# A change to a kernel

A Trainium2 kernel in raw Bass. Each change is traced through the code before it is run; then its result is given, and at the end why.

## The inputs

From the reference program:

~~~python
kernel_name = 'mk_decoder_postln_d2_seqx_r4_b11fa6'
~~~

The reference program's inputs, by name, type and shape:

~~~text
x: float32 [8, 512, 256]
ctx_1024: float32 [8, 512, 256]
mask_BxSxS2_bk1: bool [8, 512, 512]
L0_attn_norm_weight: float32 [256]
L0_attn_router_w: float32 [8, 256]
L0_attn_router_b: float32 [8]
L0_attn_w_hg: float32 [8, 512, 256]
L0_attn_w_out: float32 [8, 256, 256]
L0_xattn_Wq: float32 [256, 256]
L0_xattn_bq: float32 [256]
L0_xattn_Wk: float32 [256, 256]
L0_xattn_bk: float32 [256]
L0_xattn_Wv: float32 [256, 256]
L0_xattn_bv: float32 [256]
L0_xattn_Wo: float32 [256, 256]
L0_xattn_bo: float32 [256]
L0_ffn_Wr: float32 [256, 8]
L0_ffn_norm_w: float32 [8, 256]
L0_ffn_Wg: float32 [8, 256, 512]
L0_ffn_Wu: float32 [8, 256, 512]
L0_ffn_Wd: float32 [8, 512, 256]
L0_ffn_f_norm: float32 [256]
L0_ffn_fWg: float32 [256, 128]
L0_ffn_fWu: float32 [256, 128]
L0_ffn_fWd: float32 [128, 256]
L1_attn_Wq: float32 [256, 64]
L1_attn_Wk: float32 [256, 64]
L1_attn_Wv: float32 [256, 64]
L1_attn_Wo: float32 [64, 256]
L1_attn_bo: float32 [256]
L1_attn_Wg: float32 [256, 1]
L1_attn_bg: float32 [1]
L1_attn_decay_param: float32 [1]
L1_xattn_Wq: float32 [256, 256]
L1_xattn_bq: float32 [256]
L1_xattn_Wk: float32 [256, 256]
L1_xattn_bk: float32 [256]
L1_xattn_Wv: float32 [256, 256]
L1_xattn_bv: float32 [256]
L1_xattn_Wo: float32 [256, 256]
L1_xattn_bo: float32 [256]
L1_ffn_gate_w: float32 [256, 8]
L1_ffn_gate_b: float32 [8]
L1_ffn_expert_w: float32 [8, 256, 256]
L1_ffn_expert_b: float32 [8, 256]
~~~

## The kernel

This version passes the check below. Parts that the changes do not touch are left out, as marked.

~~~python
import math
from contextlib import ExitStack
import concourse.bass as bass
from concourse import mybir
F32 = mybir.dt.float32
BF16 = mybir.dt.bfloat16
U8 = mybir.dt.uint8
U32 = mybir.dt.uint32
ALU = mybir.AluOpType
ACT = mybir.ActivationFunctionType
AX = mybir.AxisListType
P = 128
B = 8
S = 512
D = 256
T = S // P
DH = D // P
# ... lines 18 to 25 left out
    def sb(self, name, shape, dt=F32):
        return self.ctx.enter_context(self.nc.sbuf_tensor(f"{self.stage}_{name}", shape, dt))
# ... lines 28 to 34 left out
def apart(eng, past):
    eng.sem_inc(past, 1)
def wait(eng, sem, count):
    if not isinstance(count, int) or count > 0:
        eng.wait_ge(sem, count)
# ... lines 40 to 54 left out
def stage_front(nc, a, late):
# ... lines 56 to 59 left out
    with ExitStack() as ctx:
# ... lines 61 to 71 left out
        ident = r.sb("ident", [P, P])
        small = r.sb("small", [P, 3 * B * T])
        ssq, msq = (small[:, i * B * T:(i + 1) * B * T].rearrange("p (b t) -> p b t", t=T) for i in range(2))
        st6, mv = r.sb("st6", [P, T, 6]), r.sb("mv", [P, T, 2])
# ... lines 76 to 96 left out
        x_in, v = ([late[:, 5888 + (2 * i + u) * 1024:5888 + (2 * i + u + 1) * 1024].rearrange("p (t d) -> p t d", d=D)
# ... lines 98 to 103 left out
        ps_t, ps_h, ps_g = (r.ps(n, [P, DH, S]) for n in ("ps_t", "ps_h", "ps_g"))
# ... lines 105 to 117 left out
        xn_up, t_up, xnT_up, hg_up, sig_up, g_up, val_up, h_up, o_up, z_up, steps, var_up, rstd_up, x1_up = (r.sem(n) for n in
            ("xn_up", "t_up", "xnT_up", "hg_up", "sig_up", "g_up", "val_up", "h_up", "o_up", "z_up", "steps", "var_up", "rstd_up", "x1_up"))
# ... lines 120 to 127 left out
        def _(sp):
# ... lines 129 to 142 left out
            def rows(b):
                sp.wait_ge(x1_st[b % 2], 16 * (b // 2 + 1))
                wait(sp, pt_up, b - 1)
                sp.dma_start(x_in[b % 2], tok(a["x1"][b])).then_inc(x_in_ld[b % 2], 16)
# ... lines 147 to 184 left out
        def _(pool):
            pool.memset(mhalf, -0.5).then_inc(const_up, 1)
            pool.memset(ident[:, :], 0.0).then_inc(const_up, 1)
            pool.memset(sel, 1.0).then_inc(const_up, 1)
            pool.wait_ge(const_up, 3)
            pool.affine_select(out=ident[:, :], in_=ident[:, :], compare_op=ALU.not_equal, fill=1.0, base=0,
# ... lines 191 to 205 left out
        def _(act):
            def turned(b):
                act.wait_ge(t_up, b + 1)
                wait(act, hg_up, b - 1)
                for k in range(DH):
                    ins = act.activation(xnT[b % 2][:, k, :], ps_t[:, k, :], ACT.Copy, scale=nw[:, k:k + 1])
                ins.then_inc(xnT_up, 1)
            def sigmoids(b):
# ... lines 214 to 217 left out
                act.activation(keep[b % 2], ps_g[:, :, :], ACT.Sigmoid, scale=-1.0).then_inc(sig_up, 1)
            def rows_turned(b):
                act.wait_ge(pt_up, b + 1)
                wait(act, q_up, b - 1)
                act.activation(xT[b % 2], ps_t[:, :, :], ACT.Copy).then_inc(xT_up, 1)
            def high(b, n):
# ... lines 224 to 226 left out
                for h_ in range(DH):
                    kw = dict(scale=SC, bias=bqs[:, h_:h_ + 1]) if n == 0 else dict(bias=bk[:, h_:h_ + 1])
# ... lines 229 to 264 left out
        def _(dve):
            def normalize(b):
                dve.wait_ge(inv_up, b + 1)
                wait(dve, t_up, b - 1)
# ... lines 269 to 296 left out
            def variance(b):
                dve.wait_ge(steps, 2 * b + 1)
                apart(dve, past_dve)
                for t in range(T):
                    ins = dve.bn_aggr(mv[:, t, :], st6[:, t, :])
                ins.then_inc(steps, 1)
                dve.wait_ge(steps, 2 * b + 2)
                dve.tensor_scalar(ve, mv[:, :, 1], 1e-5, None, ALU.add).then_inc(var_up, 1)
            def finish(b):
                dve.wait_ge(rstd_up, b + 1)
                wait(dve, x1_st[b % 2], 16 * (b // 2))
                for t in range(T):
                    ins = dve.tensor_scalar(x1[b % 2][:, t, :], z[:, t, :], mv[:, t, 0:1], rstd[:, t:t + 1], ALU.subtract, ALU.mult)
                ins.then_inc(x1_up, 1)
            def rest(b, n):
                dve.wait_ge(high_up, 2 * b + 2 - n)
                dve.tensor_tensor(full[n][b % 2], full[n][b % 2], parts[n][b % 2][:, 0, :, :], ALU.subtract).then_inc(rest_up, 1)
            def low(b, n):
                dve.wait_ge(mid_up, 2 * b + 2 - n)
                dve.tensor_tensor(parts[n][b % 2][:, 2, :, :], full[n][b % 2], parts[n][b % 2][:, 1, :, :], ALU.subtract).then_inc(low_up, 1)
# ... lines 317 to 322 left out
            dve.tensor_reduce(mask, ident[:, :].rearrange("p (e k) -> p k e", e=E), AX.X, ALU.add).then_inc(soft_v, 1)
# ... lines 324 to 354 left out
            for b in range(B + 1):
# ... lines 356 to 369 left out
                if b >= 1:
                    finish(b - 1)
# ... lines 372 to 379 left out
        def _(pe):
            def turn(b):
                pe.wait_ge(xn_up, b + 1)
                wait(pe, xnT_up, b)
                for k in range(DH):
                    for t in range(T):
                        ins = pe.transpose(ps_t[:, k, t * P:(t + 1) * P], xn[b % 2][:, t, k * P:(k + 1) * P], ident[:, :])
                ins.then_inc(t_up, 1)
# ... lines 388 to 408 left out
            def turn_rows(b):
# ... lines 410 to 413 left out
                for k in range(DH):
                    for t in range(T):
                        ins = pe.transpose(ps_t[:, k, t * P:(t + 1) * P], x_in[b % 2][:, t, k * P:(k + 1) * P], ident[:, :])
# ... lines 417 to 448 left out
            for k in range(DH):
                ins = pe.transpose(ps_mean[:, k, :], mean[:, k * P:(k + 1) * P], ident[0:B, 0:B])
# ... lines 451 to 457 left out
            pe.transpose(ps_small[0:E, 1, 0:B], pr[:, :], ident[0:B, 0:B]).then_inc(soft_t, 1)
# ... lines 459 to 495 left out
class Later:
    def __init__(self, nc, ctx, room):
        sb = self.carve(room)
        self.ident, self.mhalf = sb([P, P]), sb([P, T])
# ... lines 500 to 508 left out
        self.bq, self.bk, self.bv = (sb([P, DH]) for _ in range(3))
        self.bqw, self.bvw = sb([P, DH, P]), sb([P, DH, P])
        self.g_bias, self.cq_w, self.cq_b = sb([P, DH]), sb([P, DH, 2]), sb([P, 1])
        self.v_bias, self.bo = sb([P, D]), sb([P, D])
        self.ew, self.eb = sb([P, DH, E, D]), sb([E, D])
        self.gw, self.gb = sb([P, DH, E]), sb([P, E])
    def carve(self, room):
        at = [0]
        def sb(shape):
            n = math.prod(shape[1:])
            piece = room[0:shape[0], at[0]:at[0] + n]
            at[0] += n
            if len(shape) == 3:
                return piece.rearrange("p (a b) -> p a b", b=shape[2])
            if len(shape) == 4:
                return piece.rearrange("p (a b c) -> p a b c", b=shape[2], c=shape[3])
            return piece
        return sb
    def experts(self, room):
        sb = self.carve(room)
        self.wg, self.wu = ([sb([P, DH, F]) for _ in range(2)] for _ in range(2))
        self.wd, self.nw = [sb([P, F // P, D]) for _ in range(2)], [sb([P, DH]) for _ in range(2)]
    def load_expert(self, sp, a, m, done):
        e, w = m % E, m % 2
        sp.dma_start(self.wg[w][:, :, :], a["L0_ffn_Wg"][e].rearrange("(h p) f -> p h f", p=P)).then_inc(done, 16)
        sp.dma_start(self.wu[w][:, :, :], a["L0_ffn_Wu"][e].rearrange("(h p) f -> p h f", p=P)).then_inc(done, 16)
        sp.dma_start(self.wd[w][:, :, :], a["L0_ffn_Wd"][e].rearrange("(h p) n -> p h n", p=P)).then_inc(done, 16)
        sp.dma_start(self.nw[w][:, :], a["L0_ffn_norm_wP"][e]).then_inc(done, 16)
def stage_attend_route(nc, a, route_w, route_i, route_s, early, late, k):
    HU = H0 // 2
    N = B * H0
    NP = 4
    DROP = S - int(S * 0.9)
    ROUNDS = -(-DROP // 8)
# ... lines 543 to 554 stand in the diff
        vm = r.sb("vm", [P, T, 2, QH, 2 * DK])
        oT = r.sb("oT", [P, 2, S])
        wo = r.sb("wo", [P, 2, D])
        bo = r.sb("bo", [P, D])
# ... lines 559 to 573 stand in the diff
        sel = r.sb("sel", [P, T + 1, E], BF16)
        lg, ex, pos, place, ap_, far, half, one, two = (r.sb(n, [P, T, E]) for n in
            ("lg", "ex", "pos", "place", "ap", "far", "half", "one", "two"))
        pr, rep = r.sb("pr", [P, T, 2 * E]), r.sb("rep", [P, T, 2 * E])
        t8 = r.sb("t8", [P, T, 8])
        mx, sm, rs, top, tot, wab, wcd, ovf, nov = (small[:, 13 + i, :] for i in range(9))
        pf = r.sb("pf", [P, 2, T])
        pi = [r.sb(f"pi{u}", [P, 2, T], U32) for u in range(2)]
        fT = [probs[j // 2][:, 2 * (j % 2):2 * (j % 2) + 2, :] for j in range(4)]
        act_f = [probs[2][:, u, :] for u in range(2)]
        fw = probs[2][:, 2, :].rearrange("p (i h f) -> p i h f", h=DH, f=FF)
        fwd = probs[2][:, 3, 0:D]
        turned = [early[:, (16 + i) * 2 * DH * P:(17 + i) * 2 * DH * P].rearrange("p (h t q) -> p h t q", h=DH, q=P) for i in range(3)]
        fo = [probs[3][:, 2 * u:2 * u + 2, :].rearrange("p j (t d) -> p (j t) d", d=D) for u in range(2)]
        ps_s = [r.ps(f"ps_s{j}", [P, 2, S]) for j in range(2)]
        ps_t = [r.ps(f"ps_t{j}", [P, S]) for j in range(2)]
        ps_v = r.ps("ps_v", [P, S])
        ps_m = r.ps("ps_m", [P, S])
        ps_x = ps_m[:, :].rearrange("p (h t q) -> p h t q", h=DH, q=P)
        ps_x7 = ps_v[:, :].rearrange("p (h t q) -> p h t q", h=DH, q=P)
        ps_l = ps_m[:, 0:2 * E].rearrange("p (t e) -> p t e", e=E)
        ps_p = ps_m[:, 0:(T + 1) * E].rearrange("p (t e) -> p t e", e=E)
        c_ld, const_up, pad_up = r.sem("c_ld"), r.sem("const_up"), r.sem("pad_up")
        past_dve, past_pool, past_pe = (r.sem(n) for n in ("past_dve", "past_pool", "past_pe"))
        qk_ld, v_ld = [r.sem(f"qk_ld{u}") for u in range(2)], r.sem("v_ld")
        x_ld, x2_st = [r.sem(f"x_ld{u}") for u in range(2)], [r.sem(f"x2_st{u}") for u in range(2)]
        s_up, max_up, exp_up, rinv_up, norm_up, t_up = (r.sem(n) for n in
            ("s_up", "max_up", "exp_up", "rinv_up", "norm_up", "t_up"))
        copied = [r.sem(f"copied{t}") for t in range(T)]
        sums_up, left_up, kept_up, vm_up, first_up, vals_up, oT_up, y_up, add_up = (r.sem(n) for n in
            ("sums_up", "left_up", "kept_up", "vm_up", "first_up", "vals_up", "oT_up", "y_up", "add_up"))
        pick, found, xb_up, ln, scale_up, root_up, rms_up, fin_up = (r.sem(n) for n in
            ("pick", "found", "xb_up", "ln", "scale_up", "root_up", "rms_up", "fin_up"))
        xt_up, xsT_up, xT_st, lg_up, lg_v, soft_v, soft_s, link_v, sel_up, pos_up, pos_v, ind_up = (r.sem(n) for n in
            ("xt_up", "xsT_up", "xT_st", "lg_up", "lg_v", "soft_v", "soft_s", "link_v", "sel_up", "pos_up", "pos_v", "ind_up"))
        sent = [r.sem(f"sent{u}") for u in range(2)]
        fn_ld, fn_up, fn_st, f_ld, fT_ld = r.sem("fn_ld"), r.sem("fn_up"), r.sem("fn_st"), r.sem("f_ld"), [r.sem(f"fT_ld{j}") for j in range(4)]
# ... lines 611 to 614 left out
        def place_of(n):
            return n // H0, n // HU % 2, n % HU, n // HU
        def copy_tile(eng, n, t):
            h, m = n % HU, n - 2
            if not 0 <= m < N or ((h, t) in BY_VECTOR) != (eng is nc.vector):
                return
            g, hp = m // HU, m % HU
            if hp % QH == 0:
                wait(eng, first_up if hp < QH else vals_up, g - 1)
            eng.wait_ge(t_up, 4 * m + t + 1)
            dst, src, out = probT[g % 2][:, hp, t, :], ps_t[t % 2][:, :], colsum[g % 2][:, t, hp:hp + 1]
# ... lines 626 to 633 left out
        def _(sp):
# ... lines 635 to 641 left out
            def rows(b):
# ... lines 643 to 645 left out
                sp.dma_start(x_in[b % 2][:, :, :], tok(a["x1"][b])).then_inc(x_ld[b % 2], 16)
            def store_rows(b):
                sp.wait_ge(fin_up, b + 1)
                sp.dma_start(tok(a["x2"][b]), x_in[b % 2][:, :, :]).then_inc(x2_st[b % 2], 16)
            def store_turned(b, i, src):
                sp.wait_ge(xsT_up, 2 * b + i + 1)
                sp.dma_start(a["xT"][b, :, :, 2 * i * P:2 * (i + 1) * P], src[:, :, :, :].rearrange("p h t q -> p h (t q)")).then_inc(xT_st, 16)
            def load_turned(c):
                sp.wait_ge(xT_st, 32 * c + 32)
# ... lines 655 to 660 left out
            for i, n in enumerate(("fWg", "fWu")):
                sp.dma_start(xsT[:, i, :, :], a[f"L0_ffn_{n}"].rearrange("(h p) f -> p h f", p=P)).then_inc(fn_ld, 16)
# ... lines 663 to 667 left out
            for b in range(B):
# ... lines 669 to 674 left out
                if b == 0:
                    sp.wait_ge(fn_up, 2 * DH)
                    sp.dma_start(a["fw"], xsT[:, :, :, :].rearrange("p i h f -> p (i h f)")).then_inc(fn_st, 16)
                if b >= 2:
                    store_turned(b - 2, 0, xsT)
                    store_turned(b - 2, 1, xsT)
# ... lines 681 to 687 left out
            sp.wait_ge(t_up, 4 * N)
            sp.wait_ge(fn_st, 16)
# ... lines 690 to 697 left out
            store_turned(B - 2, 0, xsT)
# ... lines 699 to 737 left out
        @block.gpsimd
        def _(pool):
            pool.memset(sel[:, T, :], 0.0).then_inc(pad_up, 1)
            pool.memset(pr[:, :, :], -1.0).then_inc(pad_up, 1)
            pool.memset(carry[:, :], 0.0).then_inc(pad_up, 1)
            pool.memset(mhalf[:, :], -0.5).then_inc(const_up, 1)
            pool.memset(ident[:, :], 0.0).then_inc(const_up, 1)
            pool.memset(probs[3][:, 0, 0:P], 1.0).then_inc(const_up, 1)
            pool.memset(ones[:, :], 1.0).then_inc(const_up, 1)
            pool.iota(base_i[:, :], pattern=[[S, E]], base=1, channel_multiplier=0).then_inc(const_up, 1)
            pool.wait_ge(const_up, 5)
            pool.affine_select(out=ident[:, :], in_=ident[:, :], compare_op=ALU.not_equal, fill=1.0, base=0,
                               pattern=[[-1, P]], channel_multiplier=1).then_inc(const_up, 1)
            pool.affine_select(out=probs[3][:, 0, 0:P], in_=probs[3][:, 0, 0:P], compare_op=ALU.is_gt, fill=0.0, base=0,
                               pattern=[[1, P]], channel_multiplier=-1).then_inc(const_up, 1)
            pool.tensor_copy(base[:, :], base_i[:, :]).then_inc(const_up, 1)
            pool.wait_ge(const_up, 8)
            pool.tensor_copy(before[:, :], probs[3][:, 0, 0:P]).then_inc(const_up, 1)
            pool.memset(vm[:, :, :, :, :], 0.0).then_inc(pad_up, 1)
            def scatter(b, i):
                n, t = i // T, i % T
                if i == 0:
                    pool.wait_ge(ind_up, b + 1)
                    pool.wait_ge(fin_up, b + 1)
                    apart(pool, past_pool)
                pool.indirect_dma_start(out=a["buf"], out_offset=bass.IndirectOffsetOnAxis(ap=pi[b % 2][:, n, t:t + 1], axis=0),
                                        in_=x_in[b % 2][:, t, :], in_offset=None, bounds_check=E * CAP - 1,
                                        oob_is_err=False).then_inc(sent[b % 2], 16)
            def root(b):
                pool.wait_ge(ln, 3 * b + 3)
                pool.tensor_tensor(scale[:, :], ve[:, :], mhalf[:, :], ALU.pow).then_inc(scale_up, 1)
            def mean_square(b):
                pool.tensor_tensor(rstd[:, :], vr[:, :], mhalf[:, :], ALU.pow).then_inc(root_up, 1)
                pool.wait_ge(scale_up, b + 1)
# ... lines 772 to 783 stand in the diff
                    pool.wait_ge(c_ld, 48)
                pool.wait_ge(x_ld[b % 2], 16 * (b // 2 + 1))
                x = x_in[b % 2]
                pool.tensor_tensor(x[:, :, :], x[:, :, :], row(bo[:, :]).to_broadcast([P, T, D]), ALU.add).then_inc(xb_up, 1)
            for n in range(LAST):
                b, u, h, g = place_of(n)
                if b >= 2 and (u, h) == (0, 1):
                    root(b - 2)
                if n < N:
                    normalize(n)
                if n == 5:
                    pool.wait_ge(fn_ld, 48)
                    for i in range(2):
# ... lines 797 to 802 stand in the diff
                c, i = (n - 2) // H0 - 3, (n - 2) % H0
                if c >= 0 and i < 2 * T:
                    scatter(c, i)
            for i in range(2 * T):
                scatter(B - 3, i)
            add_bias(B - 1)
            pool.wait_ge(vals_up, 2 * B)
            for w in (k.m_wq[:, :, :], k.m_wk[:, :, :], k.m_wv[:, :, :], k.m_wo[:, :]):
                pool.memset(w, 0.0).then_inc(k_pad, 1)
            pool.memset(k.gv[:, :, :], 0.0)
# ... lines 813 to 818 stand in the diff
            pool.memset(k.masked[:, :], MASKED)
            pool.memset(k.mhalf[:, :], -0.5)
            pool.tensor_copy(k.ident[:, :], ident[:, :])
            pool.iota(k.age_i[:, :], pattern=[[1, 1]], base=0, channel_multiplier=-1).then_inc(k_pad, 1)
            pool.wait_ge(k_pad, 5)
            pool.tensor_copy(k.age[:, :], k.age_i[:, :])
            for i in range(2 * T):
                scatter(B - 1, i)
            pool.wait_ge(k_ld, 16 * 35)
            pool.tensor_copy(k.bqw[:, :, :], col(k.bq[:, :]).to_broadcast([P, DH, P]))
            pool.tensor_copy(k.bvw[:, :, :], col(k.bv[:, :]).to_broadcast([P, DH, P]))
        @block.scalar
        def _(act):
            def exponentials(n, j):
                if n >= N:
                    return
                if j == 0:
                    wait(act, t_up, 4 * (n - NP + 1))
                act.wait_ge(max_up, 2 * n + j + 1)
                if n == NP - 1 and j == 0:
                    act.wait_ge(const_up, 9)
                for t in (2 * j, 2 * j + 1):
                    ins = act.activation(probs[n % NP][:, t, :], ps_s[j][:, t % 2, :], ACT.Exp,
                                         bias=nmax[n % 2][:, t:t + 1], accum_out=rsum[n % 2][:, t:t + 1])
                ins.then_inc(exp_up, 1)
            def turned_rows(b, i, dst, src):
                act.wait_ge(xt_up, 2 * b + i + 1)
# ... lines 846 to 851 stand in the diff
            def softmax(b):
                act.wait_ge(soft_v, b + 1)
                act.activation(ex[:, :, :], lg[:, :, :], ACT.Exp).then_inc(soft_s, 1)
# ... lines 855 to 860 stand in the diff
                wait(act, f_up, c - 1)
                act.activation(act_f[c % 2], ps_s[c % 2][:, 0, :], ACT.Gelu).then_inc(gelu_up, 1)
            def fallback(c):
                act.wait_ge(f_up, c + 1)
                wait(act, fo_st[c % 2], 16 * (c // 2))
                for j in range(2):
                    ins = act.activation(fo[c % 2][:, 2 * j:2 * j + 2, :], ps_t[j][:, :].rearrange("p (t d) -> p t d", d=D), ACT.Copy)
                ins.then_inc(fo_up, 1)
            act.wait_ge(const_up, 1)
            act.activation(warm[:, :], mhalf[:, 0:1], ACT.Exp)
            for n in range(LAST):
                b, u, h, g = place_of(n)
                copy_tile(act, n, 0)
                if h == 6 and g >= 2:
                    turned_output(g - 2)
                exponentials(n, 0)
                copy_tile(act, n, 1)
                copy_tile(act, n, 2)
                exponentials(n, 1)
                copy_tile(act, n, 3)
                if b >= 2:
                    if (u, h) in ((0, 4), (0, 6)):
                        turned_rows(b - 2, h // 2 - 2, xsT, ps_x)
                    if (u, h) == (1, 0):
                        softmax(b - 2)
            turned_rows(B - 2, 0, xsT, ps_x)
            turned_output(2 * B - 2)
            gated(0)
            turned_rows(B - 2, 1, turned[0], ps_x)
            gated(1)
            fallback(0)
            softmax(B - 2)
            turned_output(2 * B - 1)
# ... lines 894 to 904 left out
        def _(dve):
# ... lines 906 to 911 left out
            def reciprocal(n):
# ... lines 913 to 916 left out
                dve.reciprocal(rinv[n % 2][:, :], rsum[n % 2][:, :]).then_inc(rinv_up, 1)
# ... lines 918 to 922 left out
            def search(g, h, places):
# ... lines 924 to 926 left out
                for step in (3 * (h - 3) + place_ for place_ in places):
                    n = (step - 1) // 2
                    if step == 0:
                        dve.wait_ge(sums_up, g + 1)
                        wait(dve, pick, start)
                        dve.tensor_scalar(left[:, ::-1], ps_m[0:HU, :], -1.0, None, ALU.mult).then_inc(left_up, 1)
                    elif step == 2 * ROUNDS + 1:
                        dve.wait_ge(found, g + 1)
                        dve.tensor_scalar(kept[:, ::-1], left[:, :], GONE, None, ALU.not_equal).then_inc(pick, 1)
                    elif step % 2:
# ... lines 937 to 940 left out
                        apart(dve, past_dve)
                        dve.max(m8[:, :], left[:, :]).then_inc(pick, 1)
# ... lines 943 to 945 left out
                    else:
                        last = n == ROUNDS - 1
                        dve.wait_ge(pick, start + 2 * n + 1 + last)
                        apart(dve, past_dve)
                        dve.match_replace(left[:, :], m8[:, :], left[:, :], GONE).then_inc(found if last else pick, 1)
            def mask_values(g):
                dve.wait_ge(kept_up, g + 1)
                dve.wait_ge(pad_up, 4)
                dve.wait_ge(v_ld, 16 * (g + 1))
                for q4 in range(2):
                    ins = dve.tensor_tensor(vm[:, :, q4, :, q4 * DK:(q4 + 1) * DK],
                                            v[:, :, q4 * QH * DK:(q4 + 1) * QH * DK].rearrange("p t (j d) -> p t j d", d=DK),
                                            ps_m[:, 0:T * HU].rearrange("p (t q j o) -> p t q j o", t=T, q=2, o=1)[:, :, q4, :, :]
                                            .to_broadcast([P, T, QH, DK]), ALU.mult)
                ins.then_inc(vm_up, 1)
            def add(b, i, src):
                x = x_in[b % 2]
                dve.wait_ge(y_up, 2 * b + i + 1)
                dve.wait_ge(xb_up, b + 1)
                dve.tensor_tensor(x[:, 2 * i:2 * i + 2, :], src[:, :].rearrange("p (t d) -> p t d", t=2),
                                  x[:, 2 * i:2 * i + 2, :], ALU.add).then_inc(add_up, 1)
            def stats(b):
                dve.wait_ge(add_up, 2 * b + 2)
                for t in range(T):
                    ins = dve.bn_stats(st6[:, t, :], x_in[b % 2][:, t, :])
                ins.then_inc(ln, 1)
                dve.wait_ge(ln, 3 * b + 1)
                wait(dve, fin_up, b)
                apart(dve, past_dve)
                for t in range(T):
                    ins = dve.bn_aggr(mv[:, t, :], st6[:, t, :])
                ins.then_inc(ln, 1)
                dve.wait_ge(ln, 3 * b + 2)
# ... lines 979 to 990 stand in the diff
                dve.tensor_tensor(lg[:, 2 * i:2 * i + 2, :], ps_l[:, :, :], col(rms[b % 2][:, 2 * i:2 * i + 2]).to_broadcast([P, 2, E]),
                                  ALU.mult).then_inc(lg_v, 1)
            def logits_last(b):
                dve.wait_ge(lg_up, 2 * b + 2)
                dve.wait_ge(rms_up, b + 1)
                dve.tensor_tensor(lg[:, :, :], ps_p[:, 0:T, :], col(rms[b % 2][:, :]).to_broadcast([P, T, E]), ALU.mult).then_inc(lg_v, 2)
            def shifted(b):
                dve.wait_ge(lg_v, 2 * b + 2)
                link(dve.tensor_reduce(mx[:, :], lg[:, :, :], AX.X, ALU.max))
                join()
                dve.tensor_tensor(lg[:, :, :], lg[:, :, :], col(mx[:, :]).to_broadcast([P, T, E]), ALU.subtract).then_inc(soft_v, 1)
            def shares(b):
                dve.wait_ge(soft_s, b + 1)
                link(dve.tensor_reduce(sm[:, :], ex[:, :, :], AX.X, ALU.add))
                join()
                link(dve.reciprocal(rs[:, :], sm[:, :]))
                join()
                link(dve.tensor_tensor(pr[:, :, 0:E], ex[:, :, :], col(rs[:, :]).to_broadcast([P, T, E]), ALU.mult))
            def best(b):
                join()
                apart(dve, past_dve)
                for t in range(T):
                    ins = dve.max(t8[:, t, :], pr[:, t, :])
                link(ins)
                join()
                link(dve.memset(t8[:, :, 2:8], -1.0))
            def chosen(b):
                join()
                apart(dve, past_dve)
                for t in range(T):
                    ins = dve.match_replace(rep[:, t, :], t8[:, t, :], pr[:, t, :], -1.0)
                link(ins)
                join()
# ... lines 1024 to 1048 left out
            def slots(b):
                join()
                dve.tensor_scalar(pf[:, 0, :], top[:, :], -1.0, None, ALU.add)
                link(dve.scalar_tensor_tensor(pf[:, 1, :], tot[:, :], -1.0, top[:, :], ALU.add, ALU.subtract))
# ... lines 1053 to 1061 left out
                link(dve.tensor_tensor(two[:, :, :], place[:, :, :], col(top[:, :]).to_broadcast([P, T, E]), ALU.not_equal))
                join()
                dve.tensor_tensor(one[:, :, :], one[:, :, :], ap_[:, :, :], ALU.mult)
                link(dve.tensor_tensor(two[:, :, :], two[:, :, :], ap_[:, :, :], ALU.mult))
                join()
                dve.tensor_reduce(wab[:, :], one[:, :, :], AX.X, ALU.add)
                link(dve.tensor_reduce(wcd[:, :], two[:, :, :], AX.X, ALU.add))
                join()
                dve.tensor_tensor(route_w[:, b, 0, :], wab[:, :], nov[:, :], ALU.mult)
                link(dve.tensor_tensor(route_w[:, b, 1, :], wcd[:, :], nov[:, :], ALU.mult))
                join()
                link(dve.scalar_tensor_tensor(wab[:, :], route_w[:, b, 0, :], 2.0, route_w[:, b, 1, :], ALU.add, ALU.add))
                join()
                dve.tensor_tensor(route_s[:, b, :], wab[:, :], rms[b % 2][:, :], ALU.mult)
            def hidden(c):
                dve.wait_ge(gelu_up, c + 1)
                dve.tensor_tensor(act_f[c % 2], act_f[c % 2], ps_s[c % 2][:, 1, :], ALU.mult).then_inc(hid_up, 1)
            for n in range(LAST):
                b, u, h, g = place_of(n)
                maxima(n, 0)
                reciprocal(n - 1)
                copy_tile(dve, n, 0)
                if h == 0 and g >= 2:
                    mask_values(g - 2)
                search(g - 1, h, (0,))
                maxima(n, 1)
                copy_tile(dve, n, 1)
                copy_tile(dve, n, 2)
                search(g - 1, h, (1, 2, 3) if h == HU - 1 else (1, 2))
                copy_tile(dve, n, 3)
                if b >= 1 and u == 1 and h in (6, 7):
                    add(b - 1, h - 6, ps_m)
                if b >= 2 and (u, h) == (0, 0):
                    stats(b - 2)
# ... lines 1096 to 1103 stand in the diff
                    shifted(b - 2)
                if b >= 3 and (u, h) == (1, 0):
                    weights(b - 3)
                if b >= 2 and (u, h) == (1, 1):
                    shares(b - 2)
                if b >= 2 and (u, h) == (1, 2):
                    best(b - 2)
# ... lines 1111 to 1117 stand in the diff
            logits(B - 2, 0)
            search(2 * B - 1, 5, (0, 1, 2))
            hidden(0)
            search(2 * B - 1, 6, (0, 1, 2))
            search(2 * B - 1, 7, (0, 1, 2, 3))
            logits(B - 2, 1)
            shifted(B - 2)
            mask_values(2 * B - 1)
            hidden(1)
            shares(B - 2)
            best(B - 2)
            chosen(B - 2)
            positions(B - 2)
            places(B - 2)
            slots(B - 2)
            add(B - 1, 0, ps_m)
# ... lines 1134 to 1140 stand in the diff
            shares(B - 1)
            best(B - 1)
            chosen(B - 1)
            positions(B - 1)
            places(B - 1)
            slots(B - 1)
            hidden(3)
            weights(B - 1)
            for c in range(4, B):
                hidden(c)
        @block.tensor
        def _(pe):
            def values(g, four, t):
                if not 0 <= g < 2 * B:
                    return
                if (four, t) == (0, 0):
                    pe.wait_ge(vm_up, g + 1)
                    wait(pe, oT_up, g)
                for j in range(QH):
                    ins = pe.matmul(ps_v[32 * j:32 * j + 32, :], vm[:, t, four, j, :], probT[g % 2][:, QH * four + j, t, :],
                                    start=(four == 0 and t == 0), stop=(four == 1 and t == T - 1))
                if t == T - 1:
                    ins.then_inc((first_up, vals_up)[four], 1)
            def scores(n, j):
                if n >= N:
                    return
                c = n // CH
                q_, keys = chunk_of(c)
                if j == 0 and n % CH == 0:
                    wait(pe, qk_ld[c % 2], 192 * ((c + 1) // 2))
                wait(pe, exp_up, 2 * (n - 1) + j + 1)
                for t in (2 * j, 2 * j + 1):
                    ins = pe.matmul(ps_s[j][:, t % 2, :], q_[:, n % CH, t * P:(t + 1) * P], keys[:, n % CH, :],
                                    start=True, stop=True)
                ins.then_inc(s_up, 1)
            def turn(m, t):
                if not 0 <= m < N:
                    return
                if m == 0 and t == 0:
                    pe.wait_ge(const_up, 6)
                if t == 0:
# ... lines 1182 to 1188 stand in the diff
                pe.wait_ge(pick, PICK * (g + 1))
                if g % 2 == 0:
                    wait(pe, add_up, 2 * (b - 1))
                elif b >= 2:
                    pe.wait_ge(lg_v, 2 * (b - 2) + 2)
                else:
# ... lines 1195 to 1201 stand in the diff
                    pe.wait_ge(copied[t], HU * (g + 1))
                wait(pe, vm_up, g)
                for t in range(T):
                    ins = pe.transpose(ps_m[0:HU, t * P:(t + 1) * P], colsum[g % 2][:, t, :], ident[:, :])
                ins.then_inc(sums_up, 1)
            def output(b, i, dst):
                if (b, i) == (0, 0):
                    pe.wait_ge(c_ld, 48)
                pe.wait_ge(oT_up, 2 * b + 2)
                if dst is ps_m and i == 0:
                    pe.wait_ge(left_up, min(2 * b + 3, 2 * B))
                    if b >= 1:
                        pe.wait_ge(pos_v, b)
                elif dst is ps_m:
                    pe.wait_ge(add_up, 2 * b + 1)
                for t in (2 * i, 2 * i + 1):
                    for g in range(2):
                        ins = pe.matmul(dst[:, (t % 2) * D:(t % 2 + 1) * D], oT[:, g, t * P:(t + 1) * P], wo[:, g, :],
                                        start=(g == 0), stop=(g == 1))
                ins.then_inc(y_up, 1)
            def turn_rows(b, i, dst):
                pe.wait_ge(fin_up, b + 1)
                if dst is ps_x and i == 0:
                    pe.wait_ge(left_up, min(2 * b + 4, 2 * B))
                elif dst is ps_x:
                    pe.wait_ge(lg_v, 2 * b + 1)
                for t in range(2):
                    for h in range(DH):
                        ins = pe.transpose(dst[:, h, t, :], x_in[b % 2][:, 2 * i + t, h * P:(h + 1) * P], ident[:, :])
                ins.then_inc(xt_up, 1)
            def logits(b, i, src, dst):
                pe.wait_ge(xsT_up, 2 * b + (i + 1 if dst is ps_l else 2))
                for t in range(2):
                    for h in range(DH):
                        ins = pe.matmul(dst[:, t, :], src[:, h, t, :], wr[:, h, :], start=(h == 0), stop=(h == DH - 1))
                ins.then_inc(lg_up, 1)
# ... lines 1238 to 1257 left out
            def down(c):
# ... lines 1259 to 1263 left out
                for t in range(T):
                    ins = pe.matmul(ps_t[t // 2][:, t % 2 * D:(t % 2 + 1) * D], act_f[c % 2][:, t * P:(t + 1) * P], fwd, start=True, stop=True)
                ins.then_inc(f_up, 1)
            scores(0, 0)
            for n in range(LAST):
# ... lines 1269 to 1284 left out
                if b >= 1 and u == 1 and h in (6, 7):
                    output(b - 1, h - 6, ps_m)
                if b >= 2 and u == 0 and h in (4, 6):
                    turn_rows(b - 2, h // 2 - 2, ps_x)
                if b >= 2 and u == 0 and h in (5, 7):
                    logits(b - 2, h // 2 - 2, xsT, ps_l)
# ... lines 1291 to 1302 left out
            logits(B - 2, 0, xsT, ps_l)
# ... lines 1304 to 1313 left out
            output(B - 1, 0, ps_m)
# ... lines 1315 to 1327 left out
def stage_experts(nc, a, route_w, route_i, route_s, k):
# ... lines 1329 to 1331 left out
    with ExitStack() as ctx:
        r = Room(nc, ctx, "ex")
        xs = [r.sb(f"xs{j}", [P, T, D]) for j in range(3)]
        xsT, out = ([r.sb(f"{n}{u}", s) for u in range(2)] for n, s in (("xsT", [P, DH, S]), ("out", [P, T, D])))
# ... lines 1336 to 1339 left out
        st6, mv, ve, rstd = r.sb("st6", [P, T, 6]), r.sb("mv", [P, T, 2]), r.sb("ve", [P, T]), r.sb("rstd", [P, T])
        sg, decay = r.sb("sg", [P, 1]), r.sb("decay", [P, FADE + 1])
        ps_t = r.ps("ps_t", [P, DH, S])
# ... lines 1343 to 1347 left out
        t_up, xsT_up, gu_up, gelu_up, hid_up, d_up, out_up = (r.sem(n) for n in
            ("t_up", "xsT_up", "gu_up", "gelu_up", "hid_up", "d_up", "out_up"))
        prod_up, kept_up, x2_ld, gat, m_f, m_var, m_root, m_x3, past_dve, past_pool = (r.sem(n) for n in
            ("prod_up", "kept_up", "x2_ld", "gat", "m_f", "m_var", "m_root", "m_x3", "past_dve", "past_pool"))
# ... lines 1352 to 1371 left out
        def _(pool):
# ... lines 1373 to 1381 left out
            apart(pool, past_pool)
# ... lines 1383 to 1389 left out
        def _(act):
            def turn(m):
                u = m % 2
                wait(act, w_ld[u], 64 * (m // 2))
                act.wait_ge(t_up, m + 1)
                wait(act, gu_up, FT * (m - 1))
                for h in range(DH):
                    ins = act.activation(xsT[u][:, h, :], ps_t[:, h, :], ACT.Copy, scale=nw[u][:, h:h + 1])
# ... lines 1398 to 1417 left out
        def _(dve):
            def combine(part):
# ... lines 1420 to 1438 left out
                elif part == 5:
                    dve.wait_ge(m_f, 5)
                    apart(dve, past_dve)
                    for t in range(T):
                        ins = dve.bn_aggr(mv[:, t, :], st6[:, t, :])
                    ins.then_inc(m_f, 1)
                    dve.wait_ge(m_f, 6)
                    dve.tensor_scalar(ve[:, :], mv[:, :, 1], 1e-5, None, ALU.add).then_inc(m_var, 1)
                else:
                    dve.wait_ge(m_root, 1)
                    for t in range(T):
                        ins = dve.tensor_scalar(k.x3[0][:, t, :], z[:, t, :], mv[:, t, 0:1], rstd[:, t:t + 1], ALU.subtract, ALU.mult)
# ... lines 1451 to 1474 left out
        def _(pe):
            def turn(m):
                pe.wait_ge(ld[m % 3], 16 * (m // 3 + 1))
                wait(pe, xsT_up, m)
                for h in range(DH):
                    for t in range(T):
                        ins = pe.transpose(ps_t[:, h, t * P:(t + 1) * P], xs[m % 3][:, t, h * P:(h + 1) * P], k.ident[:, :])
                ins.then_inc(t_up, 1)
# ... lines 1483 to 1497 left out
            for m in range(NU):
# ... lines 1499 to 1501 left out
                for j in range(FT):
                    wait(pe, hid_up, FT * m + j - 1)
                    for wt, ps in ((wg[u], ps_g[j % 2]), (wu[u], ps_u[j % 2])):
                        for h in range(DH):
                            ins = pe.matmul(ps[:, :], wt[:, h, j * P:(j + 1) * P], xsT[u][:, h, :], start=(h == 0), stop=(h == DH - 1))
# ... lines 1507 to 1517 left out
def moments(dve, then, z, st6, mv, ve, past_dve):
    for t in range(T):
        ins = dve.bn_stats(st6[:, t, :], z[:, t, :])
    then(ins)
    apart(dve, past_dve)
    for t in range(T):
        ins = dve.bn_aggr(mv[:, t, :], st6[:, t, :])
    then(ins)
    return dve.tensor_scalar(ve[:, :], mv[:, :, 1], 1e-5, None, ALU.add)
def normalized(dve, out, z, mv, rstd):
    for t in range(T):
        ins = dve.tensor_scalar(out[:, t, :], z[:, t, :], mv[:, t, 0:1], rstd[:, t:t + 1], ALU.subtract, ALU.mult)
    return ins
def stage_tail(nc, a, route_w, route_i, route_s, k):
# ... lines 1532 to 1534 left out
    with ExitStack() as ctx:
        r = Room(nc, ctx, "ta")
        ident, mhalf, stay, x3 = k.ident, k.mhalf, route_s, k.x3
# ... lines 1538 to 1540 left out
        x_in, fb = ([r.sb(f"{n}{u}", [P, T, D]) for u in range(2)] for n in ("x", "fb"))
# ... lines 1542 to 1544 left out
        qT, kT, oT = (r.sb(n, [P, S]) for n in ("qT", "kT", "oT"))
# ... lines 1546 to 1556 left out
        nmax, rsum, rinv = ([r.sb(f"{n}{j}", [P, 1]) for j in range(2)] for n in ("nmax", "rsum", "rinv"))
# ... lines 1558 to 1578 left out
        past_dve, past_pool, past_sp = (r.sem(n) for n in ("past_dve", "past_pool", "past_sp"))
# ... lines 1580 to 1594 left out
        def _(sp):
            def load(b):
                u = b % 2
                sp.dma_start(x_in[u][:, :, :], tok(a["x2"][b])).then_inc(ld[u], 16)
# ... lines 1599 to 1607 left out
            for s_ in range(B + 3):
# ... lines 1609 to 1614 left out
                if has(s_ - 1) and has(s_ + 1):
                    sp.wait_ge(x_s, T * s_)
                    sp.wait_ge(x_v, 2 * s_)
                    apart(sp, past_sp)
# ... lines 1619 to 1623 left out
        def _(pool):
            def gather(b):
                apart(pool, past_pool)
# ... lines 1627 to 1663 left out
        def _(act):
# ... lines 1665 to 1677 left out
            def m_read(b):
                act.wait_ge(m_o, b + 1)
                wait(act, m_y, b)
                act.activation(oT[:, :], ps_o[:, :], ACT.Copy).then_inc(m_oT, 1)
# ... lines 1682 to 1767 left out
        def _(dve):
            def m_front(b, part):
                u = b % 2
                if part == 0:
                    dve.wait_ge(ld[u], 32 * ((b - 1) // 2) + 32)
                    wait(dve, m_x3, b - 1)
                    for t in range(T):
                        ins = dve.tensor_scalar(z[:, t, :], x_in[u][:, t, :], stay[:, b, t:t + 1], None, ALU.mult)
# ... lines 1776 to 1789 left out
                elif part == 5:
                    dve.wait_ge(m_f, 5 * (b - 1) + 4)
                    apart(dve, past_dve)
# ... lines 1793 to 1831 left out
            def x_maxima(b, t):
# ... lines 1833 to 1836 left out
                apart(dve, past_dve)
# ... lines 1838 to 1841 left out
            def x_out(b, t):
# ... lines 1843 to 1845 left out
                dve.reciprocal(rinv[j][:, :], rsum[j][:, :]).then_inc(x_rinv, 1)
# ... lines 1847 to 1851 left out
                dve.scalar_tensor_tensor(zx[:, t, :], ps_o[:, 0:D], rinv[j][:, 0:1], x4b[:, t, :], ALU.mult, ALU.add).then_inc(x_z, 1)
# ... lines 1853 to 1865 left out
            def g_soft(c, first):
# ... lines 1867 to 1873 left out
                if first:
# ... lines 1875 to 1878 left out
                    then(dve.tensor_tensor(lg[:, :, :], lg[:, :, :], bc(mx[:, :]), ALU.subtract))
# ... lines 1880 to 2001 left out
        def _(pe):
            def turn(src):
                for h in range(DH):
                    for t in range(T):
                        ins = pe.transpose(ps_w[:, h, t * P:(t + 1) * P], src[:, t, h * P:(h + 1) * P], ident[:, :])
# ... lines 2007 to 2041 left out
            def m_out(b):
# ... lines 2043 to 2045 left out
                for t in range(T):
                    ins = pe.matmul(ps_y[:, t, :], oT[:, t * P:(t + 1) * P], m_wo[:, :], start=True, stop=True)
# ... lines 2048 to 2087 left out
            def x_exT(b, t):
# ... lines 2089 to 2092 left out
                for k in range(T):
                    ins = pe.transpose(ps_v[:, k, :], ex[j][:, k * P:(k + 1) * P], ident[:, :])
# ... lines 2095 to 2116 left out
            def g_turn_gates(c):
                pe.wait_ge(g_gate, 2 * c + 2)
                wait(pe, m_z2, min(c + 3, B))
                for t in range(T):
                    ins = pe.transpose(ps_gT[:, t, :], gate[c % 2][:, t, :], ident[:, :])
# ... lines 2122 to 2212 left out
def decoder(nc, a):
# ... lines 2214 to 2222 left out
    with ExitStack() as ctx:
        route_w = ctx.enter_context(nc.sbuf_tensor("route_w", [P, B, 3, T], F32))
        route_s = ctx.enter_context(nc.sbuf_tensor("route_s", [P, B, T], F32))
        route_i = ctx.enter_context(nc.sbuf_tensor("route_i", [P, B, 2, T], U32))
        late = ctx.enter_context(nc.sbuf_tensor("late", [P, H0 // 2 * T * S], F32))
# ... lines 2228 to 2268 left out
~~~

## The check

Each version is built for the chip and then run in the instruction-level simulator with its race detector on. The run must end, and the outputs must be finite and agree with the reference within bounds. A version can fail by a data race, a semaphore race, a deadlock, NaN or inf, wrong values, a read of memory that it has not written, or a refusal by the build. The simulator fills memory that was never written with NaN and refuses most reads of bytes that still belong to an earlier tile.

## Change 1, to the kernel above

~~~diff
--- before.py
+++ after.py
@@ -543,12 +543,13 @@
     PICK = 2 * ROUNDS + 1
     GONE = -3.0e38
     BIG = 16384.0
-    BY_VECTOR = ((0, 1), (1, 1), (2, 0), (3, 0), (5, 1))
+    BY_VECTOR = ((0, 1), (1, 1), (2, 0), (3, 0), (5, 1), (6, 1))
     LAST = N + 2
     with ExitStack() as ctx:
         r = Room(nc, ctx, "xa")
         probT = [room[:, :].rearrange("p (j t s) -> p j t s", t=T, s=S) for room in (early, late)]
         probs = [r.sb(f"probs{u}", [P, T, S]) for u in range(NP)]
+        diag = [r.sb(f"diag{u}", [P, T, P]) for u in range(2)]
         q = [r.sb(f"q{u}", [NK, CH, S], BF16) for u in range(2)]
         k_ = [r.sb(f"k{u}", [NK, CH, S], BF16) for u in range(2)]
         v = r.sb("v", [P, T, HU * DK])
@@ -559,15 +560,15 @@
         x_in = [r.sb(f"x_in{u}", [P, T, D]) for u in range(2)]
         ident = r.sb("ident", [P, P])
         colsum = [r.sb(f"colsum{u}", [P, T, HU]) for u in range(2)]
-        left = r.sb("left", [HU, S])
+        marks = r.sb("marks", [P, S])
+        left, kept = marks[0:HU, :], marks[32:32 + HU, :]
         warm = r.sb("warm", [P, 1])
         m8 = r.sb("m8", [HU, 8])
-        kept = r.sb("kept", [HU, S])
         small = r.sb("small", [P, 22, T])
         nmax, rsum, rinv, rms = ([small[:, 2 * i + u, :] for u in range(2)] for i in range(4))
         st6, mv = r.sb("st6", [P, T, 6]), r.sb("mv", [P, T, 2])
         ve, vr, scale, rstd, mhalf = (small[:, 8 + i, :] for i in range(5))
-        xsT = r.sb("xsT", [P, DH, 2, P])
+        xsT = oT[:, 1, :].rearrange("p (h t q) -> p h t q", h=DH, q=P)
         wr = r.sb("wr", [P, DH, E])
         before, ones = r.sb("before", [P, P], BF16), r.sb("ones", [P, P], BF16)
         base_i, base, carry = r.sb("base_i", [P, E], mybir.dt.int32), r.sb("base", [P, E]), r.sb("carry", [P, E])
@@ -772,12 +773,17 @@
                 pool.tensor_tensor(rms[b % 2][:, :], ve[:, :], scale[:, :], ALU.mult).then_inc(root_up, 1)
                 pool.wait_ge(root_up, 2 * b + 2)
                 pool.tensor_tensor(rms[b % 2][:, :], rms[b % 2][:, :], rstd[:, :], ALU.mult).then_inc(rms_up, 1)
+            def finish(b):
+                pool.wait_ge(scale_up, b + 1)
+                for t in range(T):
+                    ins = pool.tensor_scalar(x_in[b % 2][:, t, :], x_in[b % 2][:, t, :], mv[:, t, 0:1], scale[:, t:t + 1],
+                                            ALU.subtract, ALU.mult)
+                ins.then_inc(fin_up, 1)
             def normalize(n):
                 pool.wait_ge(rinv_up, n + 1)
-                apart(pool, past_pool)
-                for t in range(T):
-                    ins = pool.tensor_scalar(probs[n % NP][:, t, :], probs[n % NP][:, t, :], rinv[n % 2][:, t:t + 1], 1.0,
-                                             ALU.mult, ALU.mult)
+                wait(pool, t_up, 4 * (n - 1))
+                for t in range(T):
+                    ins = pool.tensor_scalar(diag[n % 2][:, t, :], ident[:, :], rinv[n % 2][:, t:t + 1], 1.0, ALU.mult, ALU.mult)
                 ins.then_inc(norm_up, 1)
             def add_bias(b):
                 if b == 0:
@@ -797,6 +803,7 @@
                         for h_ in range(DH):
                             pool.tensor_scalar(xsT[:, i, h_, :], xsT[:, i, h_, :], pf[:, 0, h_:h_ + 1], 1.0, ALU.mult, ALU.mult).then_inc(fn_up, 1)
                 if b >= 2 and (u, h) == (0, 1):
+                    finish(b - 2)
                     mean_square(b - 2)
                 if b >= 1 and (u, h) == (1, 5):
                     add_bias(b - 1)
@@ -813,6 +820,7 @@
             for i in range(2):
                 scatter(B - 2, i)
             root(B - 1)
+            finish(B - 1)
             mean_square(B - 1)
             for i in range(2, 2 * T):
                 scatter(B - 2, i)
@@ -846,6 +854,7 @@
                 if dst is xsT:
                     wait(act, xT_st, 32 * b + 16 * i)
                     act.wait_ge(fn_st, 16)
+                    act.wait_ge(y_up, 2 * b + 2)
                 else:
                     act.wait_ge(vals_up, 2 * B - 1)
                 act.activation(dst[:, :, :, :], src[:, :, :, :], ACT.Copy).then_inc(xsT_up, 1)
@@ -855,6 +864,11 @@
             def turned_output(g):
                 act.wait_ge(vals_up, g + 1)
                 wait(act, y_up, 2 * (g // 2))
+                if g % 2:
+                    act.wait_ge(fn_st, 16)
+                    held = g - 1 - (g == 2 * B - 1)
+                    wait(act, xT_st, 16 * held)
+                    wait(act, lg_up, held)
                 act.activation(oT[:, g % 2, :], ps_v[:, :], ACT.Copy).then_inc(oT_up, 1)
             def gated(c):
                 act.wait_ge(gu_up, c + 1)
@@ -979,12 +993,6 @@
                 wait(dve, rms_up, b)
                 dve.tensor_scalar(ve[:, :], mv[:, :, 1], 1.0 + 1e-6, 1e-11, ALU.mult, ALU.add)
                 dve.tensor_scalar(vr[:, :], mv[:, :, 1], 1e-5, None, ALU.add).then_inc(ln, 1)
-            def finish(b):
-                dve.wait_ge(scale_up, b + 1)
-                for t in range(T):
-                    ins = dve.tensor_scalar(x_in[b % 2][:, t, :], x_in[b % 2][:, t, :], mv[:, t, 0:1], scale[:, t:t + 1],
-                                            ALU.subtract, ALU.mult)
-                ins.then_inc(fin_up, 1)
             def logits(b, i):
                 dve.wait_ge(lg_up, 2 * b + i + 1)
                 dve.wait_ge(rms_up, b + 1)
@@ -1096,8 +1104,6 @@
                 if b >= 3 and (u, h) == (0, 1):
                     places(b - 3)
                     slots(b - 3)
-                if b >= 2 and (u, h) == (0, 2):
-                    finish(b - 2)
                 if b >= 2 and u == 0 and h in (5, 7):
                     logits(b - 2, h // 2 - 2)
                 if b >= 2 and (u, h) == (0, 7):
@@ -1111,7 +1117,6 @@
                     chosen(b - 2)
                 if b >= 2 and (u, h) == (1, 5):
                     positions(b - 2)
-            finish(B - 2)
             search(2 * B - 1, 3, (0, 1, 2))
             weights(B - 3)
             search(2 * B - 1, 4, (0, 1, 2))
@@ -1134,7 +1139,6 @@
             add(B - 1, 1, ps_v)
             stats(B - 1)
             weights(B - 2)
-            finish(B - 1)
             hidden(2)
             logits_last(B - 1)
             shifted(B - 1)
@@ -1182,7 +1186,8 @@
                     pe.wait_ge(norm_up, m + 1)
                 wait(pe, copied[(t + 2) % T], m + (t >= 2))
                 for i in range(T):
-                    ins = pe.transpose(ps_t[t % 2][:, i * P:(i + 1) * P], probs[m % NP][:, i, t * P:(t + 1) * P], ident[:, :])
+                    ins = pe.matmul(ps_t[t % 2][:, i * P:(i + 1) * P], probs[m % NP][:, i, t * P:(t + 1) * P], diag[m % 2][:, i, :],
+                                    start=True, stop=True)
                 ins.then_inc(t_up, 1)
             def masks(g):
                 b = (g + 2) // 2
@@ -1195,7 +1200,7 @@
                     pe.wait_ge(left_up, g + 1)
                 apart(pe, past_pe)
                 for t in range(T):
-                    ins = pe.transpose(ps_m[:, t * HU:(t + 1) * HU], kept[:, t * P:(t + 1) * P], ident[0:HU, 0:HU])
+                    ins = pe.transpose(ps_m[:, t * HU:(t + 1) * HU], kept[:, t * P:(t + 1) * P], ident[32:32 + HU, 32:32 + HU])
                 ins.then_inc(kept_up, 1)
             def sums(g):
                 for t in range(T):
~~~

### Trace

1. Hunks in order.
- `BY_VECTOR` gains (6, 1). `diag` is new: two [P, T, P] fp32.
- `left` and `kept` become partitions 0-7 and 32-39 of `marks`. `xsT` becomes a view of `oT[:, 1, :]`.
- `finish` moves from Vector to GpSimd. `normalize` builds `diag` instead of scaling `probs`, drops `apart`, and waits on `t_up`.
- GpSimd calls `finish` at (0, 1) and before the last `mean_square`.
- `turned_rows` waits on `y_up`. `turned_output` for odd g waits on `fn_st`, `xT_st` and `lg_up`.
- The Vector `finish` and its three calls go.
- PE `turn` becomes a matmul against `diag`. `masks` transposes from partitions 32-39.

2. Space. `diag` adds 2·4·128·4 = 4096 B per partition. Dropping `kept` frees 2048 and dropping `xsT` frees 2048. `marks` costs what `left` cost, since fewer partitions still take the same bytes. The net is 0.

3. Arithmetic of the new `turn`. `lhsT.T @ rhs` with probs block [q, k] and diag [q, q] gives out[k, q] = probs[q, k]·rinv[q], the same block the transpose of scaled rows gave. Exponentials are taken with the negative maximum as bias, so they are finite and 0·x is 0. Each 128-column block is one `start=True, stop=True` matmul, so clearing the bank's written-bits costs no partial sum. Both operands are fp32 in SBUF and the output is one bank.

4. Is `diag` reused safely? `normalize(n)` overwrites the buffer read by turn(n-2), whose last increment makes `t_up` 4(n-2)+4 = 4(n-1), exactly the wait. For n = 0 and 1 the wait is skipped and the buffers are fresh; n = 2 waits for 4; n = 127 waits for 504. The read is covered by `pe.wait_ge(norm_up, m + 1)`. `ident` is complete on GpSimd after `pool.wait_ge(const_up, 8)`. `probs[n % NP]` is overwritten only after `t_up` 4(n-3), the end of turn(n-4).

5. Does unscaled `probs` still reach PE ordered? `norm_up` follows `rinv_up`, and `reciprocal` needs the complete `rsum`, which ScalarE's exponentials write. The waits of `reciprocal` are left out but their order is untouched. The lost `apart` ordered no data: it is a bare `sem_inc`. GpSimd's `fn_ld` block already runs a pointer-scalar `tensor_scalar` straight after a wait.

6. Could the new `t_up` wait close a cycle? `normalize(n)` already needed `reciprocal(n)`, which Vector issues in trip n+1, after its copies of tile n-2. Those copies needed turn(n-2). The added wait asks for nothing later.

7. `finish` on GpSimd. Its inputs are `x_in`, `mv` and `scale`. `root` waits `ln` ≥ 3b+3, after `add`, `bn_stats`, `bn_aggr` and the `ve`/`vr` writes. `finish` then waits `scale_up` b+1. The removed Vector block held only that wait. `mv` is overwritten after `wait(dve, fin_up, b)`, now a cross-engine wait that does the job. The next `root` writes `scale` on the same engine, behind its wait on `ln`, whose last increment Vector posts after `wait(dve, fin_up, b)`. PE, SP and scatter all wait on `fin_up`. Calls: b = 2 to 7 give 0 to 5; n = 129 (b = 8, h = 1) gives 6; the tail gives 7. That is 8 increments. The last `stats(7)` waits for 7, already posted at n = 129.

8. `marks`. Vector writes partitions 32-39 from 0-7 with one tensor input, so no two-input quadrant pair arises. `max` and `match_replace` still start at 0. PE reads `kept` and `ident[32:40, 32:40]`, both starting at 32, an identity block of the right size. The Trainium skill's tensor-engine page wants the row tile to follow the operand start at 0/32/64/96, which holds. The PSUM page warns of different row tiles in one bank; the printed neighbours in `ps_m` are K = 128 operations that occupy all row groups, and the four mask transposes share one tile.

9. (6, 1) on Vector. At h = 6, m = n-2 has hp = 4. If QH is 4, Vector now waits `vals_up` g-1. ScalarE's tile 0 at the same h waits for the same value, and PE's values(g-2) needs only `mask_values(g-2)` from h = 0 and an earlier `oT_up`. Tile 1 already alternates engines at h = 0, 1, 5, with PE's `copied` waits between.

10. `xsT` over `oT[:, 1]`, early. The fW loads and the scaling use it; `turned_output(1)` waits `fn_st` 16, after the store. `turned_rows(0, 0)` at b = 2 (0, 4) waits `y_up` 2, posted by output(0) at b = 1, h = 7. `turned_output(3)` at b = 2 (1, 6) waits `xT_st` 32 and `lg_up` 2: both stores and both logits reads of row block 0. Middle, g = 9: held = 8, `xT_st` 128, `lg_up` 8, batches 0-3. g = 13: held = 12, 192 and 12. SP issues both stores back to back inside iteration b, and the first already had to land before `turned_rows(b-2, 1)`.

11. The tail. `turned_rows(6, 0, xsT)` waits `y_up` 14. `turned_output(15)` has held = 14-1 = 13: `xT_st` 208, `lg_up` 13, which covers store and logits (6, 0). Half (6, 1) goes to `turned[0]`. No wait leads back to output(7), as far as printed.

12. Can other increments meet 208? `turned_rows(6, 1, turned[0])` does not wait on `xT_st`, and it precedes `turned_output(15)`. If SP issues store (6, 1) while (6, 0) is in flight, the skill's DMA page says shared counts can mix, so 208 could pass early. In the loop this is impossible, because each second half waits for the first store. What SP waits on between the two tail stores is in lines left out. This place stays open.

13. Identity tests such as `dst is xsT` keep working because one view object is passed everywhere. `turned_output(14)` writes the other half of `oT`.

14. Weighing: data order, space, operand rules and wait order all close. The riskiest new access is the write of `oT[:, 1]` over `xsT`, closed in the loop by `wait(act, xT_st, 16 * held)` and `wait(act, lg_up, held)`. Its last use at 208 is possibly a semaphore race but not shown by printed lines. The forecast is a pass, with that residue.

Verdict before the run: it passes the check (chance of passing: 66 in 100).

### Result

The version failed with a semaphore race.

~~~text
SemaphoreRace: Activation (I-5445) waits for semaphore $142 xa_xT_st >= 208, which can be met by SP (I-2268) (incremented it to 208) and also by SP (I-2270) (incremented it to 224): on hardware the wait may pass after either.
~~~

## Trying a fix

Step 12 found it. `xa_xT_st >= 208` is the wait of `turned_output(15)`, with `held` 13; SP I-2268 is likely store (6, 0), I-2270 store (6, 1). SP can order the second after the first lands; Activation's wait can then stay as it is.

~~~diff
--- before.py
+++ after.py
@@ -698,4 +698,5 @@
                 k.load_expert(sp, a, m, k_ld)
             store_turned(B - 2, 0, xsT)
+            sp.wait_ge(xT_st, 16 * (2 * B - 3))
             store_turned(B - 2, 1, turned[0])
             rows(B - 1)
~~~

Store (6, 0) is the thirteenth, so SP waits for 13·16 = 208 before it can issue store (6, 1). The increment to 224 is then ordered after those that `turned_output(15)` counts. SP waits only for stores already issued, so no cycle arises, and space is unchanged. The residue is a second fault later in the tail, where several lines are left out; a pass is likely. Chance of passing: 84 in 100.

The patched version passed the check.

The run confirms that ordering store (6, 1) after the landing of store (6, 0) is enough; the patched version was not run on a chip. It cures the fault and keeps the whole change. It gives up the overlap of the two tail stores, and holds back SP's later DMAs. A wait for 208 in ScalarE before `turned_rows(B - 2, 1, turned[0], ps_x)` would separate them too, untested.

## Why change 1 failed

The rule: an increment that a wait does not count is safe when it is ordered after the wait or after the increments that the wait counted. Here neither held, and the detector demands one. A chip could thus overwrite `xsT` while (6, 0) is still being read, and store wrong rows in `xT`. That is not run. The kernel before the change had a separate `xsT` and no such wait.

The trace in hindsight. Step 11 went wrong at "`xT_st` 208, `lg_up` 13, which covers store and logits (6, 0)". It counted a threshold and took it to identify one DMA. The `lg_up` half holds, since both increments come from PE matmuls, which complete in order.

Step 6 also gave a false reason. Vector copies no tile 3, and at h = 4 and h = 7 it copies no tile at all, so its copies do not need all of turn(n-2). ScalarE copies tile 3 only after `exponentials(n, 1)`, so the new wait in `normalize(n)` does ask for something later, the end of `turn(n-2, 3)`. That turn's own waits are for `norm_up` n-1 and earlier copies, and the patched run ended, so no cycle arises.

Step 12 then named the actual fault with the right page, but left it "open" over unprinted SP lines, and step 14 forecast a pass.

The printed code weighed the other way. `store_turned` waits only for `xsT_up`. ScalarE has posted 14 before it reaches the 208 wait, and the guard that separates stores in the loop, `wait(act, xT_st, 32 * b + 16 * i)`, stands only under `if dst is xsT`. The second store had to be ordered after the first one's completion or after the 208 wait, and nothing printed did either; the patched version supplies the first of these in SP. The special term that subtracts 1 for g = 15 was itself the sign that a later store was being left out of the count.

To carry over. When a buffer's reuse is guarded by a semaphore that several DMAs increment, check at each wait value whether a later DMA on that semaphore is ordered after the wait or after the increments that the wait counts. Look hardest at a tail where its source moves to another buffer and skips the loop's guard.
